# A change to a kernel

A Trainium2 kernel in raw Bass. Each change is traced through the code before it is run; then its result is given, and at the end why.

## The inputs

From the reference program:

~~~python
kernel_name = 'mk_gnn_resnorm_d2_gnn_r8_6c278c'
~~~

The reference program's inputs, by name, type and shape:

~~~text
x: float32 [6250, 512]
src: int32 [106250]
dst: int32 [106250]
L0_gnn_W1: float32 [512, 512]
L0_gnn_b1: float32 [512]
L0_gnn_W2: float32 [512, 512]
L0_gnn_b2: float32 [512]
L1_gnn_W_l: float32 [512, 512]
L1_gnn_b_l: float32 [512]
L1_gnn_W_r: float32 [512, 512]
~~~

## The kernel

This version passes the check below. Parts that the changes do not touch are left out, as marked.

~~~python
from contextlib import ExitStack
import concourse.bass as bass
from concourse import mybir
P = 128
D = 512
KD = D // P
CHUNKS = 4
GROUP = CHUNKS * P
SLOTS = 8
BODY = SLOTS * CHUNKS
SPLIT = 4
STAGE = 8
NEXTS = 2
COUNT = 32
LAG = 2
PE_LAG = 2
SUMS = 2
PAIRED = 2
LOW_ROW = 32
HI_BANKS = 2
MINE = 4
RES = 4
EPS = 1e-5
SELF_LOOP_W = 2.0
def gnn_program(nc, n_nodes, x, src, dst, dst_groups, w1, b1, w2, b2, wl, bl, wr, out):
    fp32 = mybir.dt.float32
    fp32r = mybir.dt.float32r
    bf16 = mybir.dt.bfloat16
    i32 = mybir.dt.int32
    ALU = mybir.AluOpType
    ACT = mybir.ActivationFunctionType
    AX = mybir.AxisListType
    TILES = -(-n_nodes // P)
    ROWS = TILES * P
    GROUPS = dst_groups.shape[0]
    BODIES = GROUPS // SLOTS
    COLS = GROUPS * CHUNKS
    HALVES = -(-GROUPS // P)
    GROWS = GROUPS // HALVES
    LAST = TILES - 1
    NUMBERS = 3 * GROUPS + 1
    FIRST = SPLIT * PAIRED * D * 2 + (SPLIT + NEXTS) * CHUNKS * P
    assert n_nodes % P and GROUPS > SLOTS
    assert GROWS * HALVES == GROUPS and BODIES * SLOTS == GROUPS and TILES >= 6
    table = [nc.dram_tensor(f"table{n}", (ROWS, D), fp32, kind="Internal").ap() for n in range(3)]
    raw_dram = nc.dram_tensor("raw_ranges", (2, GROUPS), i32, kind="Internal").ap()
    range_dram = nc.dram_tensor("ranges_dram", (1, NUMBERS), i32, kind="Internal").ap()
    ctx = ExitStack()
    with ctx:
        def sb(name, shape, dt):
            return ctx.enter_context(nc.sbuf_tensor(name, shape, dt))
        def pb(name, shape, dt=fp32):
            return ctx.enter_context(nc.psum_tensor(name, shape, dt))
        def sem(name):
            return ctx.enter_context(nc.semaphore(name))
        mine = sb("mine", [P, MINE, D], fp32)
        stage = sb("stage", [P, STAGE, D], fp32)
        rows = sb("rows", [P, SLOTS, CHUNKS * D], fp32)
        with nc.sbuf_tensor("first_scratch", [P, FIRST], fp32) as first_scratch:
            pass
# ... lines 61 to 64 left out
        whole_hot = sb("whole_hot", [P, SPLIT, CHUNKS - PAIRED, P], fp32)
        whole_hot_next = sb("whole_hot_next", [P, NEXTS, CHUNKS - PAIRED, P], fp32)
        weight_a = sb("weight_a", [P, KD, D], fp32)
        weight_b = sb("weight_b", [P, KD, D], fp32)
        weight_l = stage[:, 0:KD, :]
        weight_r = stage[:, KD:2 * KD, :]
        bias = sb("bias", [P, D], fp32)
        ones = sb("ones", [LOW_ROW + 1, P], fp32r)
        bias_pair = sb("bias_pair", [LOW_ROW + 1, 2, D], fp32r)
        agg_sb = sb("agg_sb", [P, D], fp32)
        aggT = sb("aggT", [P, D], fp32)
        pair = sb("pair", [P, 2, D], fp32)
        z = sb("z", [P, RES, D], fp32)
        dst_rel = sb("dst_rel", [P, COLS], fp32)
        src_slot = sb("src_slot", [P, SLOTS, CHUNKS], i32)
        window = sb("window", [P, 2 * P], bf16)
        ident = sb("ident", [P, P], fp32)
        twice = sb("twice", [P, P], fp32)
        zeros = sb("zeros", [P, P], bf16)
        span = sb("span", [P, 1], fp32)
        degree = sb("degree", [P, TILES], fp32)
        dinv = sb("dinv", [P, TILES], fp32)
        rmean = sb("rmean", [P, TILES], fp32)
        share = sb("share", [P, TILES], fp32)
        stats = sb("stats", [P, 6], fp32)
        moment = sb("moment", [P, 2], fp32)
        moments = sb("moments", [P, RES, 2], fp32)
        std = sb("std", [P, RES], fp32)
        rstd = sb("rstd", [P, RES], fp32)
        eps = sb("eps", [P, 1], fp32)
# ... lines 95 to 100 left out
        def early(width, dt, size=4):
            a = at[0]
            at[0] = a + -(-width * size // 4)
            v = first_scratch[:, a:at[0]]
            return v if dt == fp32 else v.bitcast(dt)
# ... lines 106 to 153 left out
        root_made = sem("root_made")
        x_loaded = [sem(f"x_loaded{n}") for n in range(12)]
        scaled = sem("scaled")
        weights_loaded = [sem(f"weights_loaded{n}") for n in range(3)]
        own_weights_made = sem("own_weights_made")
        bias_rows_loaded = sem("bias_rows_loaded")
        bias_loaded = sem("bias_loaded")
        bias_pair_made = sem("bias_pair_made")
        table_stored = [sem(f"table_stored{n}") for n in range(4)]
        src_loaded = [sem(f"src_loaded{s}") for s in range(SLOTS)]
        gathered = [sem(f"gathered{s}") for s in range(SLOTS)]
        hi_made = sem("hi_made")
        hi_ps_made = sem("hi_ps_made")
        lo_made = sem("lo_made")
        onehot_made = sem("onehot_made")
        split_free = sem("split_free")
        agg_done = [sem(f"agg_done{n}") for n in range(3)]
        agg_taken = [sem(f"agg_taken{n}") for n in range(3)]
        own_taken = sem("own_taken")
# ... lines 173 to 186 left out
        def passes_of(eng):
            return eng.value_load(ranges[0:1, NUMBERS - 1:NUMBERS], min_val=1, max_val=TILES)
        def stand_alone(eng):
            eng.sem_inc(passed, 1)
        def as_tile(eng, value):
            tile = eng.alloc_register(f"tile{len(tiles)}")
            tiles.append(tile)
            eng.reg_mov(tile, value)
            return eng.snap(tile, min_val=0, max_val=LAST)
        def lo_of(eng, g, r):
            return as_tile(eng, eng.value_load(ranges[0:1, bass.ds(g, 1)], min_val=0, max_val=LAST) + r)
        def hi_of(eng, g, r):
            return as_tile(eng, eng.value_load(ranges[0:1, bass.ds(GROUPS + g, 1)], min_val=0, max_val=LAST) + r)
        def ahead(eng, t, k):
            return as_tile(eng, t + k)
        def back(eng, t, k):
            if isinstance(t, int):
                return t - k
            tile = eng.alloc_register(f"tile{len(tiles)}")
            tiles.append(tile)
            eng.reg_alu(tile, eng.snap(t - k), 0, ALU.max)
            return eng.snap(tile, min_val=0, max_val=LAST)
        in_rows = rows[:, :, :].rearrange("p s (c f) -> p (s c) f", f=D)
        pieces = []
        first = 0
        for size, place in ((2, stage), (STAGE - 2, stage[:, 2:STAGE, :]), (KD, weight_a), (KD, weight_b), (MINE, mine),
                            (RES, z), (SLOTS * CHUNKS, in_rows)):
# ... lines 214 to 219 left out
        def hot_of(paired, whole, q, c):
            return paired[:, q, c, :] if c < PAIRED else whole[:, q, c - PAIRED, :]
        def compare(eng, to, width, digit, at_chunk):
            return eng.tensor_tensor(
                to[:, :, :], spread[:, 0:width, :],
                digit[:, bass.ds(at_chunk, COUNT)].rearrange("p (o c) -> p o c", o=1).to_broadcast([P, width, COUNT]),
                ALU.is_equal)
        def load_piece(eng, n):
            a, b, place = pieces[n]
            eng.dma_start(place, x[a * P:b * P, :].rearrange("(t p) f -> p t f", p=P)).then_inc(x_loaded[n], 16)
        block = ctx.enter_context(nc.Block())
        @block.sync
        def _(sp):
            sp.dma_start(dst_c, dst).then_inc(edges_loaded, 16)
            sp.dma_start(dst_g[0:GROWS], dst_groups.rearrange("(a p) e -> p a e", p=GROWS)).then_inc(group_rows_loaded, 16)
            for s in range(SLOTS):
                sp.dma_start(src_slot[:, s, :], src[:, s * CHUNKS:(s + 1) * CHUNKS]).then_inc(src_loaded[s], 16)
            for row in (0, LOW_ROW):
                sp.dma_start(bias_rows[row:row + 1, 0, :], b1).then_inc(bias_rows_loaded, 16)
                sp.dma_start(bias_rows[row:row + 1, 1, :], b2).then_inc(bias_rows_loaded, 16)
            for n in range(len(pieces)):
                load_piece(sp, n)
            sp.wait_ge(raw_made, 1)
            sp.dma_start(raw_dram.rearrange("m (a p) -> p m a", p=GROWS), range_i[0:GROWS],
                         allow_slow_non_contiguous=True).then_inc(raw_stored, 16)
            sp.wait_ge(raw_stored, 16)
            sp.dma_start(raw_i, raw_dram.rearrange("m (o g) -> o (m g)", o=1)).then_inc(raw_loaded, 16)
            sp.wait_ge(masked_made, 1)
            sp.dma_start(range_dram, masked_i).then_inc(masked_stored, 16)
            sp.dma_start(bias[:, :], bl.to_broadcast([P, D])).then_inc(bias_loaded, 16)
            sp.wait_ge(masked_stored, 16)
            sp.dma_start(ranges[:, :], range_dram).then_inc(ranges_loaded, 16)
            sp.dma_start(lo_raw[:, 0:GROUPS], range_dram[0:1, 0:GROUPS].to_broadcast([P, GROUPS]))\
              .then_inc(lo_loaded, 16)
            sp.dma_start(lo_raw[:, GROUPS:GROUPS + 1], range_dram[0:1, NUMBERS - 1:NUMBERS].to_broadcast([P, 1]))\
              .then_inc(lo_loaded, 16)
            sp.wait_ge(table_stored[0], 16 * len(pieces))
            sp.dma_start(weight_a[:, :, :], w1.rearrange("(k p) n -> p k n", p=P)).then_inc(weights_loaded[0], 16)
            sp.dma_start(weight_b[:, :, :], w2.rearrange("(k p) n -> p k n", p=P)).then_inc(weights_loaded[1], 16)
            sp.dma_start(weight_l, wl.rearrange("(k p) n -> p k n", p=P)).then_inc(weights_loaded[2], 16)
            sp.dma_start(weight_r, wr.rearrange("(k p) n -> p k n", p=P)).then_inc(weights_loaded[2], 16)
            sp.wait_ge(ranges_loaded, 16)
            passes = passes_of(sp)
            for layer in range(3):
                base = sp.snap(passes * (layer * BODIES))
                with sp.Fori(0, passes) as r:
                    with sp.Fori(0, BODIES) as i:
                        n = sp.snap(base + r * BODIES + i + 1)
                        for s in range(SLOTS):
                            sp.wait_ge(gathered[s], n * (16 * CHUNKS))
                            sp.dma_start(src_slot[:, s, :], src[:, bass.ds(i * BODY + BODY + s * CHUNKS, CHUNKS)])\
                              .then_inc(src_loaded[s], 16)
            for s in range(SLOTS):
                sp.wait_ge(src_loaded[s], sp.snap(passes * (3 * BODIES * 16) + 16))
            stand_alone(sp)
        @block.gpsimd
        def _(pool):
            pool.iota(spread[:, :, :], pattern=[[1, P], [0, COUNT]], base=0, channel_multiplier=0,
                      allow_small_or_imprecise_dtypes=True).then_inc(spread_made, 1)
            pool.iota(window[:, :], pattern=[[1, 2 * P]], base=0, channel_multiplier=0,
                      allow_small_or_imprecise_dtypes=True).then_inc(consts_made, 1)
            pool.memset(zeros[:, :], 0.0).then_inc(consts_made, 1)
            pool.memset(eps[:, :], EPS).then_inc(consts_made, 1)
            pool.memset(ident[:, :], 0.0).then_inc(consts_made, 1)
            pool.memset(twice[:, :], 0.0).then_inc(consts_made, 1)
            pool.wait_ge(consts_made, 5)
            for m, v in ((ident, 1.0), (twice, SELF_LOOP_W)):
                pool.affine_select(out=m[:, :], in_=m[:, :], compare_op=ALU.not_equal, fill=v, base=0,
                                   pattern=[[-1, P]], channel_multiplier=1).then_inc(consts_made, 1)
            pool.wait_ge(ranges_loaded, 16)
            passes = passes_of(pool)
            for layer in range(3):
                pool.wait_ge(table_stored[layer], 16 * (len(pieces) if layer == 0 else TILES + RES))
                base = pool.snap(passes * (layer * BODIES))
                with pool.Fori(0, passes) as r:
                    with pool.Fori(0, BODIES) as i:
                        n = pool.snap(base + r * BODIES + i)
                        for s in range(SLOTS):
                            pool.wait_ge(src_loaded[s], n * 16 + 16)
                            pool.wait_ge(split_free, n * SLOTS + (s + 1))
                            stand_alone(pool)
                            for c in range(CHUNKS):
                                pool.indirect_dma_start(
                                    rows[:, s, c * D:(c + 1) * D], None, table[layer],
                                    bass.IndirectOffsetOnAxis(ap=src_slot[:, s, c:c + 1], axis=0))\
                                    .then_inc(gathered[s], 16)
        @block.scalar
        def _(act):
            act.wait_ge(consts_made, 7)
            act.activation(std[:, 0:1], eps[:, 0:1], ACT.Sqrt)
            act.wait_ge(degree_made, 1)
            act.activation(degree[:, :], degree[:, :], ACT.Sqrt).then_inc(root_made, 1)
            for n, (a, b, place) in enumerate(pieces):
                act.wait_ge(scaled, n + 1)
                act.dma_start(table[0][a * P:b * P, :].rearrange("(t p) f -> p t f", p=P), place)\
                   .then_inc(table_stored[0], 16)
            act.wait_ge(ranges_loaded, 16)
            passes = passes_of(act)
            seen = act.alloc_register("act_seen")
            for layer in range(3):
                normed = layer > 0
                def take_sums(t):
                    act.wait_ge(turned[layer], t + 1)
                    if layer == 2:
                        act.wait_ge(mine_loaded[layer], t * 16 + 16)
                        act.activation(pair[:, 0, :], mine[:, bass.ds(t % MINE, 1), :], ACT.Copy).then_inc(own_taken, 1)
                    act.wait_ge(agg_done[layer], t + 1)
                    act.activation(agg_sb[:, :], agg_ps[:, bass.ds(t % SUMS, 1), :], ACT.Identity,
                                   scale=scale_of[layer][:, bass.ds(t, 1)]).then_inc(agg_taken[layer], 1)
                def take_turned(k):
                    act.wait_ge(turned[layer], k + 2)
                    if layer == 2:
                        act.activation(pair[:, 1, :], turn2_ps[:, :], ACT.Copy)
                    act.activation(aggT[:, :], turn_ps[:, :], ACT.Copy).then_inc(aggT_made[layer], 1)
                def relu_first(k):
                    act.wait_ge(prod_done[layer], k + 1)
                    act.wait_ge(table_stored[layer + 1], k * 16 + 16)
                    act.activation(z[:, bass.ds(k % RES, 1), :], prod_ps[:, bass.ds(k % 2, 1), :], ACT.Relu,
                                   scale=dinv[:, bass.ds(k, 1)]).then_inc(prod_free[layer], 1)
                def take_root(k):
                    act.wait_ge(stats_made[layer], k + 1)
                    slot = bass.ds(k % RES, 1)
                    act.activation(std[:, slot], moments[:, slot, 1:2], ACT.Sqrt,
                                   bias=eps[:, 0:1]).then_inc(std_made[layer], 1)
                def normalise(k):
                    act.wait_ge(factors_made[layer], k + 1)
                    zk = z[:, bass.ds(k % RES, 1), :]
                    act.activation(zk, zk, ACT.Identity, bias=mean_term[:, bass.ds(k % RES, 1)],
                                   scale=rstd[:, bass.ds(k % RES, 1)]).then_inc(own_made[layer], 1)
                def load_x(k):
                    act.wait_ge(prod_free[layer], k + 1)
                    act.dma_start(pair[:, bass.ds(k % 2, 1), :], x[bass.ds(k * P, P), :]).then_inc(pair_loaded, 16)
                def load_mine(k):
                    act.wait_ge(mine_loaded[layer], k * 16)
                    if layer == 2:
                        act.wait_ge(own_taken, k + 1)
                    act.dma_start(mine[:, bass.ds(k % MINE, 1), :], table[layer][bass.ds(k * P, P), :])\
                       .then_inc(mine_loaded[layer], 16)
                def store(k, last=False):
                    if normed:
                        act.wait_ge(own_made[layer], k + 1)
                    else:
                        act.wait_ge(prod_free[layer], k + 3)
                    if not last:
                        act.wait_ge(table_stored[layer + 1], k * 16 + 16 * RES)
                    act.dma_start(stored_to[layer][bass.ds(k * P, P), :], z[:, bass.ds(k % RES, 1), :])\
                       .then_inc(table_stored[layer + 1], 16)
                def step(t):
                    with act.If(t > 0):
# ... lines 369 to 398 left out
                if layer == 1:
                    act.dma_start(pair[:, 0, :], x[0:P, :]).then_inc(pair_loaded, 16)
                act.wait_ge(table_stored[layer], 16 * (len(pieces) if layer == 0 else TILES + RES))
                act.dma_start(mine[:, 0, :], table[layer][0:P, :]).then_inc(mine_loaded[layer], 16)
                act.wait_ge(mine_loaded[layer], 16)
                act.dma_start(mine[:, 1, :], table[layer][P:2 * P, :]).then_inc(mine_loaded[layer], 16)
                act.reg_mov(seen, 0)
                base = act.snap(passes * (layer * BODIES * SLOTS))
                before = [act.alloc_register(f"act_before{layer}_{s}") for s in range(LAG)]
                for s in range(LAG):
                    act.reg_mov(before[s], 0)
                with act.Fori(0, passes) as r:
                    with act.Fori(0, BODIES) as i:
                        n = act.snap(base + (r * BODIES + i) * SLOTS)
                        m = act.snap((passes * (layer * BODIES) + r * BODIES + i + 1) * (16 * CHUNKS))
                        pieces_done = act.snap(n * PAIRED)
                        for s in range(SLOTS):
                            act.wait_ge(split_free, n + (s + 1 + SLOTS - SPLIT))
                            act.wait_ge(gathered[s], m)
                            for c in range(PAIRED):
                                act.wait_ge(lo_made, pieces_done + (s * PAIRED + c + 1))
                                act.activation(hi_ps[:, (s * PAIRED + c) % HI_BANKS, :], rows[:, s, c * D:(c + 1) * D],
                                               ACT.Copy).then_inc(hi_ps_made, 1)
                                if c == HI_BANKS - 1:
                                    act.activation(part_hi[:, s % SPLIT, :], rows[:, s, 0:PAIRED * D],
                                                   ACT.Copy).then_inc(hi_made, 1)
                            done = act.snap(before[s % LAG], min_val=0, max_val=LAST)
                            first = act.snap(seen, min_val=0, max_val=LAST)
                            with act.If(done > first):
                                with act.Fori(first, done) as t:
                                    step(as_tile(act, t))
                                act.reg_mov(seen, done)
# ... lines 431 to 457 left out
                else:
# ... lines 459 to 464 left out
                    store(t, last=True)
            act.wait_ge(table_stored[3], 16 * (TILES + RES))
        @block.vector
        def _(dve):
            chain = [0]
            def link(ins):
                chain[0] += 1
                ins.then_inc(dve_chain, 1)
                dve.wait_ge(dve_chain, chain[0])
# ... lines 474 to 480 left out
            def hots(q, k):
                dve.wait_ge(hots_counted, k + 1)
                compare(dve, node_hot[q], P, node_in_tile, k * COUNT).then_inc(node_hot_made, 1)
                compare(dve, tile_hot[q], TILES, tile_of, k * COUNT).then_inc(tile_hot_made, 1)
            with dve.Fori(0, COLS // (2 * COUNT)) as i:
                for q in range(2):
# ... lines 487 to 495 left out
            dve.wait_ge(counted, 1)
            dve.tensor_scalar(degree[:, :], count_ps, SELF_LOOP_W, None, ALU.add).then_inc(degree_made, 1)
            dve.wait_ge(root_made, 1)
            link(dve.reciprocal(dinv[:, :], degree[:, :]))
            for n, (a, b, place) in enumerate(pieces):
                dve.wait_ge(x_loaded[n], 16)
                for t in range(a, b):
                    last = dve.tensor_scalar(place[:, t - a, :], place[:, t - a, :], dinv[:, t:t + 1], None, ALU.mult)
                last.then_inc(scaled, 1)
            dve.wait_ge(consts_made, 7)
            dve.wait_ge(raw_loaded, 16)
# ... lines 507 to 564 left out
            for layer in range(3):
                def marked(ins):
                    ins.then_inc(linked, 1)
                    v = dve.snap(dve.snap(links) + 1)
                    dve.reg_mov(links, v)
                    return v
                def until(v):
                    dve.wait_ge(linked, v)
                    stand_alone(dve)
                def chained(ins):
                    until(marked(ins))
                def take_stats(k, f=None):
                    dve.wait_ge(prod_done[layer], k + 1)
                    dve.wait_ge(table_stored[layer + 1], k * 16 + 16)
                    slot = bass.ds(k % RES, 1)
                    zk = z[:, slot, :]
# ... lines 581 to 600 left out
                def make_reciprocal(f):
                    dve.wait_ge(std_made[layer], f + 1)
                    slot = bass.ds(f % RES, 1)
                    return marked(dve.reciprocal(rstd[:, slot], std[:, slot]))
                def make_mean_term(f, made):
                    slot = bass.ds(f % RES, 1)
                    until(made)
                    dve.scalar_tensor_tensor(out=mean_term[:, slot], in0=moments[:, slot, 0:1], scalar=-1.0,
                                             in1=rstd[:, slot].rearrange("p (o m) -> p o m", o=1),
                                             op0=ALU.mult, op1=ALU.mult).then_inc(factors_made[layer], 1)
                def make_factors(f):
                    make_mean_term(f, make_reciprocal(f))
                def step(t):
                    with dve.If(t > 2):
                        take_stats(back(dve, t, 2), back(dve, t, 3))
                    with dve.Else():
                        with dve.If(t > 1):
                            take_stats(back(dve, t, 2))
                        dve.nop()
# ... lines 620 to 630 left out
                with dve.Fori(0, passes) as r:
                    with dve.Fori(0, BODIES) as i:
                        n = dve.snap(base + (r * BODIES + i) * SLOTS)
                        pieces_done = dve.snap(n * PAIRED)
                        for s in range(SLOTS):
                            dve.wait_ge(split_free, n + (s + 1 + SLOTS - SPLIT))
                            for c in range(CHUNKS):
                                made = dve.tensor_scalar(hot_of(onehot, whole_hot, s % SPLIT, c), window[:, 0:P],
# ... lines 639 to 649 left out
                            with dve.If(dve.snap(meets_two, min_val=0, max_val=1) > 0):
                                dve.wait_ge(split_free, dve.snap(next_used[s % NEXTS]))
                                for c in range(CHUNKS):
                                    made = dve.tensor_scalar(hot_of(onehot_next, whole_hot_next, s % NEXTS, c), window[:, P:2 * P],
# ... lines 654 to 666 left out
                            dve.reg_mov(before[s % LAG], dve.snap(group_hi, min_val=0, max_val=LAST) + r)
                    dve.wait_ge(onehot_made, dve.snap(base + r * GROUPS + GROUPS))
                    chained(dve.tensor_scalar(dst_rel[:, :], dst_rel[:, :], float(P), None, ALU.subtract))
                chained(dve.tensor_scalar(dst_rel[:, :], dst_rel[:, :], span[:, :], None, ALU.add))
# ... lines 671 to 673 left out
                with dve.If(first < LAST):
                    with dve.Fori(first, LAST) as t:
                        step(as_tile(dve, t))
                dve.nop()
                for k in range(LAST - 2, LAST + 1):
                    take_stats(k, k - 1)
                make_factors(LAST)
        @block.tensor
        def _(pe):
            pe.wait_ge(consts_made, 7)
            wide_zeros = zeros[:, :].rearrange("p (o n) -> p o n", o=1).to_broadcast([P, KD, P])
            pe.sem_inc(hots_counted, 2)
            pe.sem_inc(lo_made, HI_BANKS)
            pe.sem_inc(split_free, SLOTS)
            pe.sem_inc(own_taken, MINE)
            for layer in range(3):
                pe.sem_inc(turned[layer], 1)
                pe.sem_inc(agg_taken[layer], SUMS - 1)
                pe.sem_inc(prod_free[layer], 2)
                pe.sem_inc(table_stored[layer + 1], 16 * RES)
            pe.matmul(count_ps, zeros[:, :], zeros[:, 0:TILES], start=True, stop=False)
            def count(q, k):
                pe.wait_ge(node_hot_made, k + 1)
                pe.wait_ge(tile_hot_made, k + 1)
                for c in range(COUNT):
                    last = pe.matmul(count_ps, node_hot[q][:, :, c], tile_hot[q][:, :, c], start=False, stop=False)
                last.then_inc(hots_counted, 1)
            with pe.Fori(0, COLS // (2 * COUNT)) as i:
                for q in range(2):
                    count(q, i * 2 + q)
            if COLS // COUNT % 2:
                count(0, COLS // COUNT - 1)
            pe.matmul(count_ps, zeros[:, :], zeros[:, 0:TILES], start=False, stop=True).then_inc(counted, 1)
            pe.wait_ge(ranges_loaded, 16)
            passes = passes_of(pe)
            cur = pe.alloc_register("pe_cur")
            seen = pe.alloc_register("pe_seen")
            met_two = pe.alloc_register("pe_met_two")
            pe.reg_mov(met_two, 0)
            for layer in range(3):
                weight = [weight_a, weight_b, weight_l][layer]
                def multiply(k):
                    pe.wait_ge(aggT_made[layer], k + 1)
                    pe.wait_ge(prod_free[layer], k + 1)
                    to = prod_ps[:, bass.ds(k % 2, 1), :]
                    if layer < 2:
                        pe.matmul(to, ones[:, :], bias_pair[:, layer, :], start=True, stop=False)
                    for j in range(KD):
                        last = pe.matmul(to, aggT[:, j * P:(j + 1) * P], weight[:, j, :], start=(layer == 2 and j == 0),
                                         stop=(layer < 2 and j == KD - 1))
                    if layer == 2:
                        for j in range(KD):
                            last = pe.matmul(to, pair[:, 1, j * P:(j + 1) * P], weight_r[:, j, :], start=False,
                                             stop=(j == KD - 1))
                    last.then_inc(prod_done[layer], 1)
                def turn(k):
                    pe.wait_ge(agg_taken[layer], k + SUMS)
                    if layer == 2:
                        pe.wait_ge(own_taken, k + (1 + MINE))
                        for j in range(KD):
                            pe.transpose(turn2_ps[:, j * P:(j + 1) * P], pair[:, 0, j * P:(j + 1) * P], ident[:, :])
                    for j in range(KD):
                        last = pe.transpose(turn_ps[:, j * P:(j + 1) * P], agg_sb[:, j * P:(j + 1) * P], ident[:, :])
                    last.then_inc(turned[layer], 1)
                def close(t):
                    to = agg_ps[:, bass.ds(t % SUMS, 1), :]
                    if layer < 2:
                        pe.wait_ge(mine_loaded[layer], t * 16 + 16)
                        last = pe.matmul(to, twice[:, :], mine[:, bass.ds(t % MINE, 1), :], start=False, stop=True)
                    else:
                        last = pe.matmul(to, zeros[:, :], wide_zeros, start=False, stop=True)
                    last.then_inc(agg_done[layer], 1)
                def open_next(t):
                    if not isinstance(t, int):
                        pe.wait_ge(agg_taken[layer], t + 1)
                    bank = (t + 1) % SUMS
                    pe.matmul(agg_ps[:, bass.ds(bank, 1), :], zeros[:, :], wide_zeros, start=True, stop=False)
                def finish(t):
                    close(t)
                    open_next(t)
                def step(t):
                    with pe.If(t > 0):
                        multiply(back(pe, t, 1))
                    pe.nop()
                    turn(t)
                def add_chunks(t, s, paired, whole, h, chunks):
                    to = agg_ps[:, bass.ds(t % SUMS, 1), :]
                    q = s % SPLIT
                    for c in chunks:
                        hot = hot_of(paired, whole, h, c)
                        if c < PAIRED:
                            pe.matmul(to, hot, part_hi[:, q, c * D:(c + 1) * D], start=False, stop=False)
                            last = pe.matmul(to, hot, part_lo[:, q, c * D:(c + 1) * D], start=False, stop=False)
                        else:
                            last = pe.matmul(to, hot, rows[:, s, c * D:(c + 1) * D], start=False, stop=False)
                    return last
                if layer < 2:
                    pe.wait_ge(weights_loaded[layer], 16)
                    pe.wait_ge(bias_pair_made, 2)
                else:
                    pe.wait_ge(own_weights_made, KD)
                open_next(-1)
                pe.reg_mov(cur, 0)
                pe.reg_mov(seen, 0)
                before = [pe.alloc_register(f"pe_before{layer}_{s}") for s in range(PE_LAG)]
                for s in range(PE_LAG):
                    pe.reg_mov(before[s], 0)
                base = pe.snap(passes * (layer * BODIES * SLOTS))
                with pe.Fori(0, passes) as r:
                    with pe.Fori(0, BODIES) as i:
                        n = pe.snap(base + (r * BODIES + i) * SLOTS)
                        pieces_done = pe.snap(n * PAIRED)
                        for s in range(SLOTS):
                            lo = lo_of(pe, i * SLOTS + s, r)
                            hi = hi_of(pe, i * SLOTS + s, r)
                            first = pe.snap(cur, min_val=0, max_val=LAST)
                            with pe.If(lo > first):
                                with pe.Fori(first, lo) as t:
                                    finish(as_tile(pe, t))
                            pe.nop()
                            pe.wait_ge(onehot_made, n + (s + 1))
                            pe.wait_ge(hi_made, n + (s + 1))
                            pe.wait_ge(lo_made, pieces_done + ((s + 1) * PAIRED + HI_BANKS))
                            add_chunks(lo, s, onehot, whole_hot, s % SPLIT, range(CHUNKS - 1))
                            with pe.If(hi > lo):
                                add_chunks(lo, s, onehot, whole_hot, s % SPLIT, range(CHUNKS - 1, CHUNKS))
                                finish(lo)
                                v = pe.snap(pe.snap(met_two) + 1)
                                pe.reg_mov(met_two, v)
                                pe.wait_ge(onehot_next_made, v)
                                last = add_chunks(hi, s, onehot_next, whole_hot_next, s % NEXTS, range(CHUNKS))
                                last.then_inc(split_free, 1)
                            with pe.Else():
                                add_chunks(lo, s, onehot, whole_hot, s % SPLIT, range(CHUNKS - 1, CHUNKS)).then_inc(split_free, 1)
                            pe.reg_mov(cur, hi)
                            done = pe.snap(before[s % PE_LAG], min_val=0, max_val=LAST)
                            first = pe.snap(seen, min_val=0, max_val=LAST)
                            with pe.If(done > first):
                                with pe.Fori(first, done) as t:
                                    step(as_tile(pe, t))
                                pe.reg_mov(seen, done)
                            pe.reg_mov(before[s % PE_LAG], hi)
                close(LAST)
                first = pe.snap(seen, min_val=0, max_val=LAST)
                with pe.If(first < LAST):
                    with pe.Fori(first, LAST) as t:
                        step(as_tile(pe, t))
                pe.nop()
                multiply(LAST - 1)
                turn(LAST)
                multiply(LAST)
def kernel(x, src, dst, L0_gnn_W1, L0_gnn_b1, L0_gnn_W2, L0_gnn_b2, L1_gnn_W_l, L1_gnn_b_l, L1_gnn_W_r):
# ... lines 826 to 828 left out
    x, src, dst = np.asarray(x), np.asarray(src), np.asarray(dst)
    n_nodes, n_edges = x.shape[0], src.shape[0]
    tiles = -(-n_nodes // P)
    bodies = -(-n_edges // (BODY * P))
    edges = bodies * BODY * P
    x_rows = np.zeros((tiles * P, D), x.dtype)
    x_rows[:n_nodes] = x
    src_all = np.zeros(edges, src.dtype)
    src_all[:n_edges] = src
    dst_all = np.full(edges, n_nodes, dst.dtype)
    dst_all[:n_edges] = dst
    src_cols = src_all.reshape(-1, P).T
    arrays = {
        "x_rows": x_rows,
        "src_cols": np.concatenate([src_cols, src_cols[:, :BODY]], axis=1),
        "dst_cols": dst_all.reshape(-1, P).T,
        "dst_groups": dst_all.reshape(-1, GROUP),
        "w1": np.asarray(L0_gnn_W1), "b1": np.asarray(L0_gnn_b1).reshape(1, D),
        "w2": np.asarray(L0_gnn_W2), "b2": np.asarray(L0_gnn_b2).reshape(1, D),
        "wl": np.asarray(L1_gnn_W_l).T, "bl": np.asarray(L1_gnn_b_l).reshape(1, D),
        "wr": np.asarray(L1_gnn_W_r).T,
    }
    arrays = {k: np.ascontiguousarray(v) for k, v in arrays.items()}
    nc = bacc.Bacc("TRN2", target_bir_lowering=False, num_devices=1)
    args = [nc.dram_tensor(k, v.shape, mybir.dt.from_np(v.dtype), kind="ExternalInput").ap() for k, v in arrays.items()]
    out = nc.dram_tensor("y_rows", (tiles * P, D), mybir.dt.float32, kind="ExternalOutput").ap()
    gnn_program(nc, n_nodes, *args, out)
    result = run_bass_kernel_spmd(nc, [arrays], core_ids=[0])
    return result.results[0]["y_rows"][:n_nodes]
~~~

## The check

Each version is built for the chip and then run in the instruction-level simulator with its race detector on. The run must end, and the outputs must be finite and agree with the reference within bounds. A version can fail by a data race, a semaphore race, a deadlock, NaN or inf, wrong values, a read of memory that it has not written, or a refusal by the build. The simulator fills memory that was never written with NaN and refuses most reads of bytes that still belong to an earlier tile.

## Change 1, to the kernel above

~~~diff
--- before.py
+++ after.py
@@ -18,11 +18,12 @@
 PAIRED = 2
 LOW_ROW = 32
 HI_BANKS = 2
+TAIL_REGS = 16
 MINE = 4
 RES = 4
 EPS = 1e-5
 SELF_LOOP_W = 2.0
-def gnn_program(nc, n_nodes, x, src, dst, dst_groups, w1, b1, w2, b2, wl, bl, wr, out):
+def gnn_program(nc, n_nodes, x, src, src_tail, dst, dst_groups, w1, b1, w2, b2, wl, bl, wr, out):
     fp32 = mybir.dt.float32
     fp32r = mybir.dt.float32r
     bf16 = mybir.dt.bfloat16
@@ -41,7 +42,7 @@
     NUMBERS = 3 * GROUPS + 1
     FIRST = SPLIT * PAIRED * D * 2 + (SPLIT + NEXTS) * CHUNKS * P
     assert n_nodes % P and GROUPS > SLOTS
-    assert GROWS * HALVES == GROUPS and BODIES * SLOTS == GROUPS and TILES >= 6
+    assert GROWS * HALVES == GROUPS and BODIES * SLOTS == GROUPS and TILES >= 6 and BODIES % 2 == 0
     table = [nc.dram_tensor(f"table{n}", (ROWS, D), fp32, kind="Internal").ap() for n in range(3)]
     raw_dram = nc.dram_tensor("raw_ranges", (2, GROUPS), i32, kind="Internal").ap()
     range_dram = nc.dram_tensor("ranges_dram", (1, NUMBERS), i32, kind="Internal").ap()
@@ -76,7 +77,9 @@
         pair = sb("pair", [P, 2, D], fp32)
         z = sb("z", [P, RES, D], fp32)
         dst_rel = sb("dst_rel", [P, COLS], fp32)
-        src_slot = sb("src_slot", [P, SLOTS, CHUNKS], i32)
+        src_body = sb("src_body", [P, 2, SLOTS, CHUNKS], i32)
+        tail_numbers = sb("tail_numbers", [1, P], i32)
+        tail = sb("tail", [P, 2, D], fp32)
         window = sb("window", [P, 2 * P], bf16)
         ident = sb("ident", [P, P], fp32)
         twice = sb("twice", [P, P], fp32)
@@ -160,7 +163,11 @@
         bias_loaded = sem("bias_loaded")
         bias_pair_made = sem("bias_pair_made")
         table_stored = [sem(f"table_stored{n}") for n in range(4)]
-        src_loaded = [sem(f"src_loaded{s}") for s in range(SLOTS)]
+        src_loaded = [sem(f"src_loaded{b}") for b in range(2)]
+        tail_loaded = sem("tail_loaded")
+        tail_fetched = [sem(f"tail_fetched{n}") for n in range(3)]
+        tail_used = sem("tail_used")
+        final_gathered = sem("final_gathered")
         gathered = [sem(f"gathered{s}") for s in range(SLOTS)]
         hi_made = sem("hi_made")
         hi_ps_made = sem("hi_ps_made")
@@ -232,8 +239,10 @@
         def _(sp):
             sp.dma_start(dst_c, dst).then_inc(edges_loaded, 16)
             sp.dma_start(dst_g[0:GROWS], dst_groups.rearrange("(a p) e -> p a e", p=GROWS)).then_inc(group_rows_loaded, 16)
-            for s in range(SLOTS):
-                sp.dma_start(src_slot[:, s, :], src[:, s * CHUNKS:(s + 1) * CHUNKS]).then_inc(src_loaded[s], 16)
+            for b in range(2):
+                sp.dma_start(src_body[:, b, :, :], src[:, b * BODY:(b + 1) * BODY].rearrange("p (s c) -> p s c", c=CHUNKS))\
+                  .then_inc(src_loaded[b], 16)
+            sp.dma_start(tail_numbers[:, :], src_tail[0:1, :]).then_inc(tail_loaded, 16)
             for row in (0, LOW_ROW):
                 sp.dma_start(bias_rows[row:row + 1, 0, :], b1).then_inc(bias_rows_loaded, 16)
                 sp.dma_start(bias_rows[row:row + 1, 1, :], b2).then_inc(bias_rows_loaded, 16)
@@ -260,17 +269,34 @@
             sp.dma_start(weight_r, wr.rearrange("(k p) n -> p k n", p=P)).then_inc(weights_loaded[2], 16)
             sp.wait_ge(ranges_loaded, 16)
             passes = passes_of(sp)
+            number = [sp.alloc_register(f"sp_number{q}") for q in range(TAIL_REGS)]
             for layer in range(3):
-                base = sp.snap(passes * (layer * BODIES))
+                sp.wait_ge(table_stored[layer], 16 * (len(pieces) if layer == 0 else TILES + RES))
+                base = sp.snap(passes * (layer * (BODIES // 2)))
                 with sp.Fori(0, passes) as r:
-                    with sp.Fori(0, BODIES) as i:
-                        n = sp.snap(base + r * BODIES + i + 1)
-                        for s in range(SLOTS):
-                            sp.wait_ge(gathered[s], n * (16 * CHUNKS))
-                            sp.dma_start(src_slot[:, s, :], src[:, bass.ds(i * BODY + BODY + s * CHUNKS, CHUNKS)])\
-                              .then_inc(src_loaded[s], 16)
-            for s in range(SLOTS):
-                sp.wait_ge(src_loaded[s], sp.snap(passes * (3 * BODIES * 16) + 16))
+                    with sp.Fori(0, BODIES // 2) as i:
+                        n = sp.snap(base + r * (BODIES // 2) + i + 1)
+                        sp.wait_ge(tail_loaded, n * 16)
+                        stand_alone(sp)
+                        sp.wait_ge(tail_used, n)
+                        stand_alone(sp)
+                        for q in range(P):
+                            if q % TAIL_REGS == 0:
+                                sp.load(number, tail_numbers[0:1, q:q + TAIL_REGS])
+                            row = sp.snap(number[q % TAIL_REGS], min_val=0, max_val=n_nodes - 1)
+                            sp.dma_start(tail[q:q + 1, 1, :], table[layer][bass.ds(row, 1), :])\
+                              .then_inc(tail_fetched[layer], 16)
+                            if q == P // 2 + TAIL_REGS:
+                                sp.wait_ge(gathered[SLOTS - 1], n * (32 * (CHUNKS - 1)) - 16 * (CHUNKS - 1))
+                                sp.dma_start(src_body[:, 0, :, :], src[:, bass.ds(i * (2 * BODY) + 2 * BODY, BODY)]
+                                             .rearrange("p (s c) -> p s c", c=CHUNKS)).then_inc(src_loaded[0], 16)
+                        sp.dma_start(tail_numbers[:, :], src_tail[bass.ds(i + 1, 1), :]).then_inc(tail_loaded, 16)
+                        sp.wait_ge(gathered[SLOTS - 1], n * (32 * (CHUNKS - 1)))
+                        sp.dma_start(src_body[:, 1, :, :], src[:, bass.ds(i * (2 * BODY) + 3 * BODY, BODY)]
+                                     .rearrange("p (s c) -> p s c", c=CHUNKS)).then_inc(src_loaded[1], 16)
+            for b in range(2):
+                sp.wait_ge(src_loaded[b], sp.snap(passes * (3 * (BODIES // 2) * 16) + 16))
+            sp.wait_ge(tail_loaded, sp.snap(passes * (3 * (BODIES // 2) * 16) + 16))
             stand_alone(sp)
         @block.gpsimd
         def _(pool):
@@ -291,18 +317,25 @@
             for layer in range(3):
                 pool.wait_ge(table_stored[layer], 16 * (len(pieces) if layer == 0 else TILES + RES))
                 base = pool.snap(passes * (layer * BODIES))
+                pool_pairs = pool.snap(passes * (layer * (BODIES // 2)))
                 with pool.Fori(0, passes) as r:
-                    with pool.Fori(0, BODIES) as i:
-                        n = pool.snap(base + r * BODIES + i)
-                        for s in range(SLOTS):
-                            pool.wait_ge(src_loaded[s], n * 16 + 16)
-                            pool.wait_ge(split_free, n * SLOTS + (s + 1))
-                            stand_alone(pool)
-                            for c in range(CHUNKS):
-                                pool.indirect_dma_start(
-                                    rows[:, s, c * D:(c + 1) * D], None, table[layer],
-                                    bass.IndirectOffsetOnAxis(ap=src_slot[:, s, c:c + 1], axis=0))\
-                                    .then_inc(gathered[s], 16)
+                    with pool.Fori(0, BODIES // 2) as i:
+                        n = pool.snap(base + (r * BODIES + i * 2))
+                        p = pool.snap(pool_pairs + (r * (BODIES // 2) + i))
+                        for b in range(2):
+                            pool.wait_ge(src_loaded[b], p * 16 + 16)
+                            for s in range(SLOTS):
+                                pool.wait_ge(split_free, n * SLOTS + (b * SLOTS + s + 1))
+                                stand_alone(pool)
+                                for c in range(CHUNKS):
+                                    final = s == SLOTS - 1 and c == CHUNKS - 1
+                                    if final and b == 1:
+                                        continue
+                                    place = tail[:, 0, :] if final else rows[:, s, c * D:(c + 1) * D]
+                                    pool.indirect_dma_start(
+                                        place, None, table[layer],
+                                        bass.IndirectOffsetOnAxis(ap=src_body[:, b, s, c:c + 1], axis=0))\
+                                        .then_inc(final_gathered if final else gathered[s], 16)
         @block.scalar
         def _(act):
             act.wait_ge(consts_made, 7)
@@ -411,10 +444,11 @@
                     with act.Fori(0, BODIES) as i:
                         n = act.snap(base + (r * BODIES + i) * SLOTS)
                         m = act.snap((passes * (layer * BODIES) + r * BODIES + i + 1) * (16 * CHUNKS))
+                        final_m = act.snap((passes * (layer * BODIES) + r * BODIES + i + 1) * (16 * (CHUNKS - 1)))
                         pieces_done = act.snap(n * PAIRED)
                         for s in range(SLOTS):
                             act.wait_ge(split_free, n + (s + 1 + SLOTS - SPLIT))
-                            act.wait_ge(gathered[s], m)
+                            act.wait_ge(gathered[s], m if s < SLOTS - 1 else final_m)
                             for c in range(PAIRED):
                                 act.wait_ge(lo_made, pieces_done + (s * PAIRED + c + 1))
                                 act.activation(hi_ps[:, (s * PAIRED + c) % HI_BANKS, :], rows[:, s, c * D:(c + 1) * D],
@@ -686,6 +720,9 @@
             pe.sem_inc(lo_made, HI_BANKS)
             pe.sem_inc(split_free, SLOTS)
             pe.sem_inc(own_taken, MINE)
+            pe.sem_inc(tail_used, 1)
+            for layer in range(3):
+                pe.sem_inc(tail_fetched[layer], 16 * P)
             for layer in range(3):
                 pe.sem_inc(turned[layer], 1)
                 pe.sem_inc(agg_taken[layer], SUMS - 1)
@@ -710,6 +747,9 @@
             seen = pe.alloc_register("pe_seen")
             met_two = pe.alloc_register("pe_met_two")
             pe.reg_mov(met_two, 0)
+            parity = pe.alloc_register("pe_parity")
+            half = pe.alloc_register("pe_half")
+            half2 = pe.alloc_register("pe_half2")
             for layer in range(3):
                 weight = [weight_a, weight_b, weight_l][layer]
                 def multiply(k):
@@ -757,6 +797,7 @@
                     pe.nop()
                     turn(t)
                 def add_chunks(t, s, paired, whole, h, chunks):
+                    final = rows[:, s, (CHUNKS - 1) * D:] if s < SLOTS - 1 else tail[:, bass.ds(odd, 1), :]
                     to = agg_ps[:, bass.ds(t % SUMS, 1), :]
                     q = s % SPLIT
                     for c in chunks:
@@ -765,7 +806,8 @@
                             pe.matmul(to, hot, part_hi[:, q, c * D:(c + 1) * D], start=False, stop=False)
                             last = pe.matmul(to, hot, part_lo[:, q, c * D:(c + 1) * D], start=False, stop=False)
                         else:
-                            last = pe.matmul(to, hot, rows[:, s, c * D:(c + 1) * D], start=False, stop=False)
+                            from_rows = final if c == CHUNKS - 1 else rows[:, s, c * D:(c + 1) * D]
+                            last = pe.matmul(to, hot, from_rows, start=False, stop=False)
                     return last
                 if layer < 2:
                     pe.wait_ge(weights_loaded[layer], 16)
@@ -783,6 +825,14 @@
                     with pe.Fori(0, BODIES) as i:
                         n = pe.snap(base + (r * BODIES + i) * SLOTS)
                         pieces_done = pe.snap(n * PAIRED)
+                        pe.reg_alu(parity, i, 1, ALU.bitwise_and)
+                        odd = pe.snap(parity, min_val=0, max_val=1)
+                        pe.reg_alu(half, pe.snap(i + 1), 1, ALU.logical_shift_right)
+                        odds = pe.snap(half, min_val=0, max_val=BODIES // 2)
+                        pe.reg_alu(half2, pe.snap(i + 2), 1, ALU.logical_shift_right)
+                        evens = pe.snap(half2, min_val=1, max_val=BODIES // 2)
+                        fetched = pe.snap((r * (BODIES // 2) + odds + 1) * (16 * P))
+                        finals = pe.snap((passes * (layer * (BODIES // 2)) + r * (BODIES // 2) + evens) * 16)
                         for s in range(SLOTS):
                             lo = lo_of(pe, i * SLOTS + s, r)
                             hi = hi_of(pe, i * SLOTS + s, r)
@@ -792,6 +842,11 @@
                                     finish(as_tile(pe, t))
                             pe.nop()
                             pe.wait_ge(onehot_made, n + (s + 1))
+                            if s == SLOTS - 1:
+                                pe.wait_ge(tail_fetched[layer], fetched)
+                                stand_alone(pe)
+                                pe.wait_ge(final_gathered, finals)
+                                stand_alone(pe)
                             pe.wait_ge(hi_made, n + (s + 1))
                             pe.wait_ge(lo_made, pieces_done + ((s + 1) * PAIRED + HI_BANKS))
                             add_chunks(lo, s, onehot, whole_hot, s % SPLIT, range(CHUNKS - 1))
@@ -805,6 +860,10 @@
                                 last.then_inc(split_free, 1)
                             with pe.Else():
                                 add_chunks(lo, s, onehot, whole_hot, s % SPLIT, range(CHUNKS - 1, CHUNKS)).then_inc(split_free, 1)
+                            if s == SLOTS - 1:
+                                with pe.If(odd > 0):
+                                    pe.sem_inc(tail_used, 1)
+                                pe.nop()
                             pe.reg_mov(cur, hi)
                             done = pe.snap(before[s % PE_LAG], min_val=0, max_val=LAST)
                             first = pe.snap(seen, min_val=0, max_val=LAST)
@@ -840,7 +899,8 @@
     src_cols = src_all.reshape(-1, P).T
     arrays = {
         "x_rows": x_rows,
-        "src_cols": np.concatenate([src_cols, src_cols[:, :BODY]], axis=1),
+        "src_cols": np.concatenate([src_cols, src_cols[:, :2 * BODY]], axis=1),
+        "src_tail": np.concatenate([src_cols[:, 2 * BODY - 1::2 * BODY], src_cols[:, 2 * BODY - 1:2 * BODY]], axis=1).T,
         "dst_cols": dst_all.reshape(-1, P).T,
         "dst_groups": dst_all.reshape(-1, GROUP),
         "w1": np.asarray(L0_gnn_W1), "b1": np.asarray(L0_gnn_b1).reshape(1, D),
~~~

### Trace

1. The hunks, in order.
   - `TAIL_REGS = 16`, a new `src_tail` argument, and an assert that `BODIES` is even.
   - SBUF: `src_slot` becomes `src_body [P, 2, SLOTS, CHUNKS]`; `tail_numbers [1, P]` and `tail [P, 2, D]` are new.
   - Semaphores: `src_loaded` goes from eight to two; `tail_loaded`, `tail_fetched[3]`, `tail_used`, `final_gathered` are new.
   - sync: first loads by body; then per pair of bodies 128 row copies into `tail[:, 1]` and reloads of both `src_body` halves and `tail_numbers`.
   - gpsimd: loop over pairs. Slot 7 chunk 3 goes to `tail[:, 0]` on `final_gathered` for even bodies and is skipped for odd ones.
   - scalar: slot 7 waits for 48 per body.
   - tensor: presets, parity arithmetic, two waits at slot 7, `pe.sem_inc(tail_used, 1)` after odd bodies, and the last chunk taken from `tail` for s = 7.
   - host: `src_cols` gets 64 extra columns; `src_tail` is built.

2. Space and shapes. Growth is 4096 + 512 + 128 bytes per partition. The printed buffers come to about 173 KiB plus edge-sized ones against roughly 208 KiB; some lines are left out, but the growth is small. `tail[:, bass.ds(odd, 1), :]` has the form of the legal `mine[:, bass.ds(t % MINE, 1), :]` and is fp32 like `rows`.

3. Host indices. `src_cols[:, 63::64]` is chunk 3 of slot 7 of each odd body, which is the chunk the pool skips. The extra row serves `src_tail[i + 1]` at the last pair, and the 64 extra columns serve `i*64 + 64` and `i*64 + 96` there. All in bounds; the wrap gives the first pair again.

4. Wait counts on the tensor engine. For i = 0, 1, 2, 3, `odds` is 0, 1, 1, 2 and `evens` is 1, 1, 2, 2. `fetched` is 2048, 4096, 4096, 6144 in the first pass, matching the preset 2048 plus 128 × 16 per pair. `finals` is 16, 16, 32, 32, matching one gather per pair. In layer 1 `finals` starts from `passes*(BODIES//2)`, while `tail_fetched` is separate per layer and carries no base. The counts agree.

5. Gather counts. Slot 7 now has three copies per body in both parities, so `final_m` = 48, 96, 144. sync's waits are 48 then 96 for n = 1, 144 then 192 for n = 2. Can odd-body increments fill the even wait? The odd slot-7 gathers need `split_free` ≥ 16 at body 1, which needs group 7 of body 0 multiplied, which needs scalar's wait for 48. That closes it.

6. Deadlock. sync pair 1: `tail_used` ≥ 1 is met by the preset; `gathered[7]` ≥ 48 needs only pool body 0, whose slot 7 waits `split_free` ≥ 8, the preset. Then ≥ 96 needs group 7 of body 0, which needs `tail_fetched` 2048 (preset) and `final_gathered` 16. Pair 2 needs `tail_used` ≥ 2, given after body 1, which needs only pair 1's row copies. At a layer change sync waits `table_stored`, which needs no sync work still to come. No cycle appears.

7. Reuse of `tail[:, 0]`. Body 2's final gather follows `split_free` ≥ 24, hence sixteen groups completed. That increment rides on the matmul, `last.then_inc(split_free, 1)` or the Else form, and group 7 of body 0 is among them. Ordered.

8. Reuse of `tail[:, 1]`. The reader is the chunk-3 matmul at s = 7 of an odd body. What releases it is `with pe.If(odd > 0): pe.sem_inc(tail_used, 1)`, a separate instruction after the matmul rather than its `then_inc`. Does it show that the matmul has finished? The Trainium skill's PSUM page states that semaphore ops run on the sequencer, which waits only for earlier instructions to be dispatched, so such an increment can fire while the matmul is in flight. No wait on `split_free` stands between the two.

9. Following the other side: sync at n = 2 waits `tail_loaded` ≥ 32 and `tail_used` ≥ 2, then immediately copies rows into `tail[q:q+1, 1, :]`. Its earlier wait, `gathered[7]` ≥ 96, speaks of the odd gather, not of the multiply. `stand_alone(sp)` adds no edge to the tensor engine. So the body-1 matmul's read of `tail[:, 1]` and the pair-2 writes have no completion edge between them. The first row copy takes some time to reach SBUF, which may hide this in timing, but it is not an order.

10. Reuse of `src_body[:, 0]`. The old code waited for 64, all four chunks, on every slot before rewriting that slot. Now sync waits only `gathered[SLOTS - 1]` ≥ 48, then rewrites all of `src_body[:, 0, :, :]`. The last reader of that half is the final gather, which takes offsets `src_body[:, 0, 7, 3:4]` and signals `final_gathered`. sync never waits on `final_gathered`.

11. Does the 48 imply it? Those increments come from c = 0, 1, 2, and the final gather is issued after them. Completion of an earlier copy says nothing about a later one having read its offsets. The pool could still be building descriptors for c = 3 when sync's copy writes those bytes. `tail_used` ≥ n concerns the previous pair. This is a second unordered pair of accesses, arising already at pair 1. The skill's DMA page also denies FIFO completion per issuing engine, so gathers of slots 0 to 6 rest only on the pool reading their offsets in program order. For the odd half, chunk 3 is not gathered, so its wait of 96 covers slot 7.

12. Remaining places. `tail_numbers` is rewritten after the last `sp.load` on the same sequencer, whose values the row copies use; closed by program order. Reuse of `number` registers follows issue of the copies that used them. `odd` is bound before any call of `add_chunks`.

13. Weighing. Counts, bounds and progress hold. Two releases do not cover their last reader: `src_body[:, 0]` against the final even gather, met in the first pair, and `tail[:, 1]` against the odd body's last matmul, met at the second pair. Each is a missing edge whatever the schedule, though delays may keep the bytes right. With a race detector on, the forecast is a data race, first on `src_body[:, 0]` or else on `tail[:, 1]`. The doubt is how the detector treats offset reads and a bare increment on the tensor queue.

Verdict before the run: it fails with a data race (chance of passing: 27 in 100).

### Result

The version failed with a data race.

~~~text
RaceCondition: Single-core race (core 0)
WRITE(src_body) without proper synchronization with prior op READ(src_body) that updates final_gathered to 16, but this WRITE only waited on final_gathered >= 0. The current op is SDMA packets on HWDGE queue of SP (qSPDynamicHW) engines 0,1,2,3,4,5,6,7,8,9,10,11,12,13,14,15 (#111 on engine 0).
Prior Instruction I-3161 :  PL DMACopy out=[dt.float32@tail_set:[[1024, 128], [1, 512]]] in=[dt.float32@table0_set:[[512, 6272], [1, 512]], dt.int32@src_body_set+31:[[64, 128], [1, 1]], R[Pool_last_index_3159]] queue=qPoolDynamic mode=Copy oob_is_err=True cce_op=AluOpType.bypass single_packet=False ant_dge_precooked=False  update:S[final_gathered]+=16
Current Instruction I-704 :  SP DMACopy out=[dt.int32@src_body_set:[[64, 128], [1, 32]], R64[SP_bcreg0_lo:SP_bcreg0_hi]] in=[dt.int32@src_cols_set:R[SP_tmp_702][[896, 128], [1, 32]], R64[SP_bcreg0_lo:SP_bcreg0_hi]] queue=qSPDynamicHW mode=Copy oob_is_err=True cce_op=AluOpType.bypass single_packet=False ant_dge_precooked=True  update:S[src_loaded0]+=16
~~~

## Trying a fix

Steps 10 and 11 found it: I-704 overwrites `src_body` while I-3161 may still read `src_body_set+31`, because sync waits on `final_gathered >= 0`. The reload needs `n * 16`. Step 8's bare `tail_used` increment has the same slip; waiting for `split_free` supplies completion.

~~~diff
--- before.py
+++ after.py
@@ -288,5 +288,5 @@
                               .then_inc(tail_fetched[layer], 16)
                             if q == P // 2 + TAIL_REGS:
-                                sp.wait_ge(gathered[SLOTS - 1], n * (32 * (CHUNKS - 1)) - 16 * (CHUNKS - 1))
+                                sp.wait_ge(final_gathered, n * 16)
                                 sp.dma_start(src_body[:, 0, :, :], src[:, bass.ds(i * (2 * BODY) + 2 * BODY, BODY)]
                                              .rearrange("p (s c) -> p s c", c=CHUNKS)).then_inc(src_loaded[0], 16)
@@ -863,4 +863,5 @@
                             if s == SLOTS - 1:
                                 with pe.If(odd > 0):
+                                    pe.wait_ge(split_free, n + 2 * SLOTS)
                                     pe.sem_inc(tail_used, 1)
                                 pe.nop()
~~~

The final even gather is the last reader of half 0, and earlier gathers come before it on each ring. Pair n's row copies and its reload of `src_body[:, 0]` need only groups of earlier pairs, so no cycle arises. After an odd body `split_free` reaches the preset 8 plus n plus 8, so the new wait ends. The remaining doubt is whether the detector accepts ring order for slots 0 to 6, or finds another race behind this one. Chance of passing: 82 in 100.

The patched version passed the check.

The run confirms that waiting for `final_gathered` closes the reported race and that the run now ends with correct values; the patched version was not run on a chip. The patch cures the fault. The `split_free` hunk was not tested alone, so it is not proven. It makes the tensor queue itself wait for each odd body's last matmul; a wait on `split_free` in sync before the row copies would order the same pair.

## Why change 1 failed

The rule is the Trainium skill's DMA page: a transfer that depends on an earlier one waits for that one's completion semaphore. SP's copy and the Pool's gather use different queues, which nothing else orders. The old kernel was protected by counting all four chunks of a slot on `gathered[s]` and waiting for 64.

The final gather's completion also covers the offset reads of the gathers before it, which are on the same queue.

A chip has no edge here either: SP could overwrite offsets before the Pool has used them, and the Pool's gather would then fetch wrong rows. No run shows how often.

The trace in hindsight. The forecast before the first run was right. Steps 10 and 11 decided it: they named the half, the last reader and the missing wait, and placed them in the first pair. Step 11 is wrong that the gathers of slots 0 to 6 rest only on program order: ring order covers their offset reads as well. The counts of steps 4 and 5 hold. Step 2 left part of the space sum to left-out lines, and the build went through. The doubt about offset reads is settled: the detector treats them as reads.

The gap of steps 8 and 9 was never reported. The patched version mends it, but no run had the first fault cured with the bare increment still in place, so how the detector treats that increment stays open.

To carry over. When one copy of a group is moved to its own semaphore, list every wait that relied on the old count, including those that free the gather's offset buffer, and add the new semaphore wherever the wait must still cover that copy and nothing else orders it.
